# A change to a kernel

A Trainium2 kernel in raw Bass. Each change is traced through the code before it is run; then its result is given, and at the end why.

## The inputs

From the reference program:

~~~python
kernel_name = 'mk_flamingo_gated_d2_seqx_r8_2a051a'
~~~

The reference program's inputs, by name, type and shape:

~~~text
x: float32 [64, 128, 128]
ctx_1024: float32 [64, 77, 128]
mask_BxS2_bf1: bool [64, 77]
g_xattn: float32 [2]
g_ffn: float32 [2]
L0_xattn_Wq: float32 [128, 1024]
L0_xattn_Wk: float32 [128, 1024]
L0_xattn_Wv: float32 [128, 1024]
L0_xattn_Wo: float32 [1024, 128]
L0_xattn_bo: float32 [128]
L0_ffn_W_in: float32 [128, 512]
L0_ffn_b_in: float32 [512]
L0_ffn_W_out: float32 [512, 128]
L0_ffn_b_out: float32 [128]
L1_xattn_Wq: float32 [1024, 128]
L1_xattn_Wkv: float32 [2048, 128]
L1_xattn_Wout: float32 [128, 1024]
L1_xattn_b_out: float32 [128]
L1_ffn_W_fc: float32 [512, 128]
L1_ffn_W_proj: float32 [128, 512]
~~~

## The kernel

This version passes the check below. Parts that the changes do not touch are left out, as marked.

~~~python
from contextlib import ExitStack
import concourse.bass as bass
import concourse.mybir as mybir
F32 = mybir.dt.float32
F32R = mybir.dt.float32r
BF16 = mybir.dt.bfloat16
U8 = mybir.dt.uint8
ALU = mybir.AluOpType
ACT = mybir.ActivationFunctionType
X_AXIS = mybir.AxisListType.X
BATCH, QUERIES, KEYS, CH = 64, 128, 77, 128
HEADS, HEAD_DIM, FF = 16, 64, 512
INNER = HEADS * HEAD_DIM
GROUP = 4
GROUPS = BATCH // GROUP
PAIR = 2 * GROUP
HK = HEADS * KEYS
CHUNKS = -(-HK // 128)
LAST = HK - 128 * (CHUNKS - 1)
# ... lines 20 to 23 left out
TILE_KEYS = 16
TILES = -(-KEYS // TILE_KEYS)
TAIL = KEYS - TILE_KEYS * (TILES - 1)
# ... lines 27 to 33 left out
FC = FF // 128
# ... lines 35 to 38 left out
STEPS, BETA, THRESHOLD = 5, 0.9, 1.0
RANGE, SCALE = 4, 3
def wait(engine, sem, value):
    if not isinstance(value, int) or value > 0:
        engine.wait_ge(sem, value)
def settle(engine, p):
    engine.wait_ge(p["const"], 4)
def keep_busy(nc, p, bank, count):
    for _ in range(count):
        nc.tensor.matmul(bank, p["ident"][:, :], p["ident"][:, :], start=True, stop=True)
# ... lines 49 to 60 left out
def load_x(sp, p, w, g):
    wait(sp, p["x_in"][g % 4], 16 * (g // 4))
    rows = slice(g * GROUP, (g + 1) * GROUP)
    sp.dma_start(p["X"][:, rows, :], w["x"][rows].rearrange("b q d -> q b d")).then_inc(p["x_in"][g % 4], 16)
def context_buffers(nc, s, layer):
    c = {"C": s.enter_context(nc.sbuf_tensor(f"C_{layer}", [KEYPAD, CTX, GROUP, CH], F32)),
         "Chi": s.enter_context(nc.sbuf_tensor(f"Chi_{layer}", [128, CTX, KEYCOLS], F32R)),
         "Clo": s.enter_context(nc.sbuf_tensor(f"Clo_{layer}", [128, CTX, KEYCOLS], F32R)),
         "Vhi": s.enter_context(nc.sbuf_tensor(f"Vhi_{layer}", [128, 2, OCTET], F32R)),
         "Vlo": s.enter_context(nc.sbuf_tensor(f"Vlo_{layer}", [128, 2, OCTET], F32R))}
# ... lines 71 to 77 left out
def turn_context(nc, p, c, bank, g):
    for b in range(GROUP):
        last = nc.tensor.transpose(bank[:, b * KEYPAD:(b + 1) * KEYPAD], c["C"][0:KEYPAD, g % CTX, b, :],
# ... lines 81 to 84 left out
def context_hi(nc, c, bank, g):
    nc.scalar.activation(by_key(c["Chi"][:, g % CTX, :], KEYS), by_key(bank, KEYPAD), ACT.Copy).then_inc(c["chi_out"], 1)
def context_lo(nc, c, bank, g):
    nc.vector.tensor_tensor(by_key(c["Clo"][:, g % CTX, :], KEYS), by_key(bank, KEYPAD),
                            by_key(c["Chi"][:, g % CTX, :], KEYS).bitcast(F32), ALU.subtract).then_inc(c["clo_out"], 1)
# ... lines 90 to 94 left out
        rows = by_key(whole[:, g % CTX, :], KEYS).bitcast(F32)
# ... lines 96 to 103 left out
def places(n, half, odd):
    return slice(8 * half + odd, 8 * half + 8, 2) if n == 0 else slice(2 * odd + half, HEADS, 4)
def fold_weights(nc, p, layer, w, loaded, ctx, ctx_dram):
    turn = "v" if "v" in w["turn"] else "o"
    with ExitStack() as tmp:
# ... lines 109 to 111 left out
        gcol = tmp.enter_context(nc.sbuf_tensor(f"gcol{layer}", [128, 1], F32))
# ... lines 113 to 120 left out
        sem = {n: tmp.enter_context(nc.semaphore(f"{n}_{layer}")) for n in
# ... lines 122 to 145 left out
        def _(pool):
            if layer == 0:
                nc.gpsimd.memset(p["ident"][:, :], 0.0).then_inc(p["const"], 1)
                nc.gpsimd.memset(p["identb"][:, :], 0.0).then_inc(p["const"], 1)
# ... lines 150 to 153 left out
                for m in (p["ident"], p["identb"]):
# ... lines 155 to 159 left out
        def _(pe):
            pe.wait_ge(p["const"], 4)
            spare = ctx_banks[1][:, 0:128]
            if layer == 0:
                keep_busy(nc, p, spare, 14)
# ... lines 165 to 171 left out
            keep_busy(nc, p, spare, 6 if layer == 0 else 2)
            for n in "vo":
                pe.wait_ge(loaded[n], 16)
            for half in range(2):
                pe.wait_ge(sem["turned_out"], half + 1)
                for j in range(4):
                    for odd in range(2):
                        rows = slice(64 * odd, 64 * odd + 64)
# ... lines 180 to 182 left out
            if layer == 1:
                keep_busy(nc, p, spare, 6)
# ... lines 185 to 187 left out
            keep_busy(nc, p, turn_banks[0][:, 0, :], 10)
        @block.scalar
        def _(act):
            act.dma_start(gcol[:, :], w["gate"].partition_broadcast(128)).then_inc(sem["params_in"], 16)
            act.dma_start(borow[:, :], w["bias"].partition_broadcast(128)).then_inc(sem["params_in"], 16)
            for half in range(2):
                act.wait_ge(sem["turned"], half + 1)
                nc.scalar.activation(heads_first[:, 4 * half:4 * half + 4, :], turn_banks[half][:, :, :],
                                     ACT.Copy).then_inc(sem["turned_out"], 1)
            for half in range(2):
                act.wait_ge(sem["folded"], half + 1)
                for odd in range(2):
                    nc.scalar.activation(p["Bhi"][:, places(1, half, odd), :], banks[2 * half + odd][:, :, :],
                                         ACT.Copy).then_inc(sem["hi_done"], 1)
# ... lines 202 to 206 left out
            nc.scalar.activation(p["gate"][:, :], gcol[:, :], ACT.Tanh).then_inc(sem["gate_done"], 1)
        @block.vector
        def _(dve):
            for i in range(CTX):
                nc.vector.memset(ctx["C"][:, i, :, :], 0.0).then_inc(sem["padded"], 1)
            if layer == 1:
                dve.wait_ge(m_in, 16)
                nc.vector.tensor_scalar(MB[:, :, :], M8[:, :].unsqueeze(1).to_broadcast([BATCH, HEADS, KEYS]),
                                        MASKED, -MASKED, ALU.mult, ALU.add).then_inc(bias_made, 1)
            for half in range(2):
# ... lines 217 to 220 left out
                for odd in range(2):
                    dve.wait_ge(sem["hi_done"], 2 * half + odd + 1)
                    heads = places(1, half, odd)
                    nc.vector.tensor_tensor(p["Blo"][:, heads, :], banks[2 * half + odd][:, :, :],
                                            p["Bhi"][:, heads, :].bitcast(F32), ALU.subtract).then_inc(sem["lo_done"], 1)
            dve.wait_ge(sem["gate_done"], 1)
            dve.wait_ge(sem["params_in"], 32)
            nc.vector.tensor_scalar(p["gbias"][:, :], borow[:, :], p["gate"][:, 0:1], None, ALU.mult)
def spiking_buffers(nc, s, G, ST, ctx):
# ... lines 230 to 232 left out
        rows = G[:, half, :, :, :].rearrange("p b h k -> p (b h k)")
        return rows[:, FC * 512 * i:FC * 512 * (i + 1)].rearrange("p (c n) -> p c n", n=512)
    d = {"R": [hidden(1, i) for i in range(2)], "R2": [hidden(0, i) for i in range(2)],
# ... lines 236 to 241 left out
def centre_rows(nc, p, d, rows):
    return nc.gpsimd.tensor_tensor(d["XC"], p["X"][:, rows, :], p["mv"][:, rows, 0:1].to_broadcast([128, GROUP, CH]),
                                   ALU.subtract).then_inc(d["xc_done"], 1)
def normalise_rows(nc, p, d, rows):
    return nc.gpsimd.tensor_tensor(d["XN"], d["XC"], p["rs"][:, rows].unsqueeze(2).to_broadcast([128, GROUP, CH]),
                                   ALU.mult).then_inc(d["xn_done"], 1)
def turn_rows(nc, p, d, bank):
    for b in range(GROUP):
        last = nc.tensor.transpose(bank[:, 128 * b:128 * b + 128], d["XN"][:, b, :], p["ident"][:, :])
    last.then_inc(d["xt_turned"], 1)
def up_chunk(nc, d, w, out, half, c):
    f = slice(128 * c, 128 * c + 128)
# ... lines 254 to 258 left out
def attention(nc, p, layer, ctx, G, ST, ctx_dram, w, loaded, ffn=None, early=None, spiking=None):
    with ExitStack() as s:
        def sb(name, shape, dt=F32):
            return s.enter_context(nc.sbuf_tensor(f"{name}_{layer}", shape, dt))
        def ps(name, shape):
            return s.enter_context(nc.psum_tensor(f"{name}_{layer}", shape, F32))
        def sem(name):
            handle = s.enter_context(nc.semaphore(f"{name}_{layer}"))
            if layer == 0:
                p["spent"].append(handle.num)
            return handle
# ... lines 270 to 283 left out
        RC = sb("RC", [128, 2, HEADS])
# ... lines 285 to 334 left out
        def probabilities(t, n):
# ... lines 336 to 338 left out
            if n < 2:
                e = e.rearrange("p h (t k) -> p t h k", k=TILE_KEYS)
                out = out.rearrange("p (t h k) -> p t h k", h=HEADS, k=TILE_KEYS)
                scale = RC[:, t % 2, :].unsqueeze(1).unsqueeze(3).to_broadcast([128, 2, HEADS, TILE_KEYS])
            else:
                out = out.rearrange("p (h k) -> p h k", k=TAIL)
                scale = RC[:, t % 2, :].unsqueeze(2).to_broadcast([128, HEADS, TAIL])
            return out, e, scale
# ... lines 347 to 349 left out
        def _(sp):
# ... lines 351 to 355 left out
            def fetch(t):
# ... lines 357 to 360 left out
                wait(sp, out_ready, t - VRING + 1)
# ... lines 362 to 405 left out
        def _(pe):
# ... lines 407 to 413 left out
            def make_keys(bank, g, head):
                out, hi, lo = bank[:, 0:KEYCOLS], Chi[:, g % CTX, :], Clo[:, g % CTX, :]
# ... lines 416 to 418 left out
            def make_values(bank, v):
                octet, t, q = v // BLOCKS, v % BLOCKS // QUARTERS, v % QUARTERS
                rows = tile_rows(t)
                out = bank[0:rows, :]
# ... lines 423 to 427 left out
            def turn_weight(n, half):
                step = 2 * "qk".index(n) + half
                pe.wait_ge(loaded[n], 16)
                wait(pe, w_turned_out, step - 1)
# ... lines 432 to 435 left out
            def fold(half):
# ... lines 437 to 441 left out
                for j in range(4):
                    for odd in range(2):
                        rows = slice(64 * odd, 64 * odd + 64)
# ... lines 445 to 452 left out
            for n in range(BLOCKS):
                wait(pe, first_out[n % 2], n // 2 - 1)
# ... lines 455 to 468 left out
            for n in range(BLOCKS, FIRST):
                wait(pe, first_out[n % 2], n // 2 - 1)
# ... lines 471 to 475 left out
            def begin_spiking(t):
                def turn_early(g, bank):
                    pe.wait_ge(early["xn_done"], g + 1)
                    turn_rows(nc, p, early, bank)
                def up(g, c, bank):
                    pe.wait_ge(early["xlo_out"], g + 1)
                    up_chunk(nc, early, spiking, bank[:, :], g % 2, c)
# ... lines 483 to 503 left out
            def slot(t):
# ... lines 505 to 508 left out
                def produce(j):
                    if j < len(todo):
                        kind, which = todo[j]
                        m = MADE[t] + j
                        wait(pe, made_out, m - 1)
# ... lines 514 to 522 left out
                def scores(u):
                    if not cur:
                        return
                    if u == 0 and b == 0:
                        pe.wait_ge(xt_out, group + 1)
                        wait(pe, made_out, MADE[t])
                    wait(pe, shifted, (t - 1) * 3 + u + 1)
# ... lines 530 to 539 left out
                def turn_probs(n):
# ... lines 541 to 543 left out
                    if n < 2:
                        wait(pe, p_out, (t - 1) * 3 + n - 1 if n else (t - 1) * 3)
# ... lines 546 to 556 left out
                def weigh(n):
# ... lines 558 to 560 left out
                    if n == 0:
                        wait(pe, x_done, t - 1)
# ... lines 563 to 576 left out
                if b == 2 and nxt:
                    wait(pe, x_done, t - 1)
                    turn_x(group + 1)
                if b == 3 and cur and group + CTX < GROUPS:
                    wait(pe, x_done, t - 1)
# ... lines 582 to 589 left out
                if layer == 0 and t == 17:
                    pe.wait_ge(x_done, t - 1)
                    pe.wait_ge(f_step, ROUNDED)
                    for c in range(FC):
                        last = nc.tensor.transpose(pO[:, 64 * c:64 * c + 64].bitcast(BF16), WQ[:, c, :], p["identb"][:, :])
# ... lines 595 to 600 left out
                if layer == 0 and not cur:
                    keep_busy(nc, p, pP[0][:, 0:128], 8)
# ... lines 603 to 616 left out
                if not todo:
# ... lines 618 to 621 left out
                    if not cur:
                        keep_busy(nc, p, pP[0][:, 0:128], 12)
# ... lines 624 to 631 left out
        def _(act):
            def x_out(g):
                act.wait_ge(xt_turned, g + 1)
                nc.scalar.activation(XT[:, g % 2, :, :].rearrange("p b q -> p (b q)"), pO[:, :],
                                     ACT.Copy).then_inc(xt_out, 1)
            def keys_out(bank, g, head):
                return nc.scalar.activation(G[0:live, g % 2, :, head, :],
                                            bank[0:live, 0:KEYCOLS].rearrange("p (b k) -> p b k", k=KEYS), ACT.Copy)
            def values_out(bank, v):
                rows = tile_rows(v % BLOCKS // QUARTERS)
                wait(act, sent[v % RING], 16 * (v // RING))
                return nc.scalar.activation(ST[0:rows, v % RING, :], bank[0:rows, :], ACT.Copy)
            def weight_out(n, half):
                act.wait_ge(w_turned, 2 * "qk".index(n) + half + 1)
                nc.scalar.activation(hd[n][:, 4 * half:4 * half + 4, :], pT[half][:, :, :], ACT.Copy).then_inc(w_turned_out, 1)
            def fold_hi(half):
                act.wait_ge(folded, half + 1)
                for odd in range(2):
                    nc.scalar.activation(p["Ahi"][:, places(0, half, odd), :], fold_banks[half][odd], ACT.Copy,
                                         scale=HEAD_DIM ** -0.5).then_inc(ahi_out, 1)
# ... lines 652 to 667 left out
            def early_hi(g, bank):
                act.wait_ge(early["xt_turned"], g + 1)
                nc.scalar.activation(early["Xhi"][g % 2], bank[:, :], ACT.Copy).then_inc(early["xhi_out"], 1)
            def early_hidden(chunks):
                for g, c, bank in chunks:
                    act.wait_ge(sent[c], 16 * sends(OCTETS * BLOCKS, c))
                    wait(act, early["square_done"], (g - 1) * FC + c + 1)
                    act.wait_ge(early["up_ready"], g * FC + c + 1)
                    nc.scalar.activation(ST[:, c, :], bank[:, :], ACT.Relu).then_inc(early["relu_done"], 1)
                for g, c, bank in chunks:
# ... lines 678 to 680 left out
            def slot(t):
# ... lines 682 to 685 left out
                def produced(j):
                    if j < len(todo):
                        kind, which = todo[j]
                        m = MADE[t] + j
                        if b == 0 and j == 0:
                            wait(act, score_ready, t * 3)
# ... lines 692 to 702 left out
                def probs_out(n):
                    if prev:
# ... lines 705 to 707 left out
                        if n == 0:
                            wait(act, out_ready, t - 1)
                        nc.scalar.activation(PT[0:rows, c0:c1, :], pT[n % 2][0:rows, 0:c1 - c0, :],
                                             ACT.Copy).then_inc(p_out, 1)
# ... lines 712 to 721 left out
                if layer == 0 and t == 5:
                    act.wait_ge(f_turned, 1)
                    nc.scalar.activation(WT[:, :, :].rearrange("p c n -> p (c n)"), pO[:, :], ACT.Copy).then_inc(f_copied, 1)
                if layer == 0 and t == 17:
                    act.wait_ge(f_back, 1)
                    nc.scalar.activation(ffn["WIN"][:, :], pO[:, 0:FF // 2].bitcast(BF16), ACT.Copy).then_inc(f_done, 1)
# ... lines 728 to 761 left out
        def _(dve):
            def statistics(g):
                if layer == 0:
                    dve.wait_ge(p["x_in"][g % 4], 16 * (g // 4 + 1))
                for b in range(GROUP):
                    last = nc.vector.bn_stats(BN[:, b, :], p["X"][:, g * GROUP + b, :])
# ... lines 768 to 773 left out
                wait(dve, rs_done, g)
                nc.vector.tensor_scalar(VE[:, :], MV[:, :, 1], EPS, None, ALU.add).then_inc(ve_done, 1)
            def normalise(g):
                dve.wait_ge(rs_done, g + 1)
                wait(dve, xt_turned, g)
                for b in range(GROUP):
                    last = nc.vector.tensor_scalar(XN[:, b, 0:live], p["X"][:, g * GROUP + b, 0:live], MV[:, b, 0:1],
                                                   RS[:, b:b + 1], ALU.subtract, ALU.mult)
                last.then_inc(xn_done, 1)
            def statistics_after(n, first, stop):
                rows = slice(first, stop)
                for t in range(first, stop):
                    last = nc.vector.bn_stats(BN[:, t % GROUP, :], p["X"][:, t, :])
# ... lines 787 to 791 left out
                if layer == 0:
                    nc.vector.tensor_reduce(p["rowmax"][:, rows], p["X"][:, rows, :], X_AXIS, ALU.max)
                dve.wait_ge(mv2_done, n + 1)
                nc.vector.tensor_scalar(p["rs"][:, rows], p["mv"][:, rows, 1], EPS, None, ALU.add).then_inc(ve2_done, 1)
                if layer == 0:
                    nc.vector.tensor_reduce(p["rowmin"][:, rows], p["X"][:, rows, :], X_AXIS, ALU.min)
            if layer == 1:
                nc.vector.memset(XN[:, :, live:CH], 1.0).then_inc(one_done, 1)
            def fold_lo(half):
                for odd in range(2):
                    dve.wait_ge(ahi_out, 2 * half + odd + 1)
                    heads = places(0, half, odd)
                    nc.vector.scalar_tensor_tensor(
                        out=p["Alo"][:, heads, :], in0=fold_banks[half][odd], scalar=HEAD_DIM ** -0.5,
                        in1=p["Ahi"][:, heads, :].bitcast(F32), op0=ALU.mult, op1=ALU.subtract).then_inc(alo_out, 1)
            for n in range(1, BLOCKS, 2):
                dve.wait_ge(first_made, n + 1)
                rows = tile_rows(n // QUARTERS)
                wait(dve, sent[n % RING], 16 * (n // RING))
# ... lines 811 to 827 left out
            def normalise_last(n):
# ... lines 829 to 831 left out
                out, e, scale = probabilities(t, n)
                nc.vector.tensor_tensor(out, e, scale, ALU.mult).then_inc(last_ready, 1)
            def largest_weights():
# ... lines 835 to 844 left out
                nc.vector.tensor_scalar(SC[:, :, :], SC[:, :, :], 127.0, None, ALU.mult).then_inc(f_step, 1)
            def round_weights():
# ... lines 847 to 849 left out
                for c in range(FC):
                    nc.vector.tensor_scalar(WOUT[:, c, :], WOUT[:, c, :], SC[:, 1, c:c + 1], ROUND, ALU.mult, ALU.add)
                for c in range(FC):
                    nc.vector.tensor_scalar(WT[:, c, :], WT[:, c, :], SC[:, 0, c:c + 1], ROUND, ALU.mult, ALU.add)
                nc.vector.drain()
                nc.vector.tensor_scalar(WQ[:, :, :], WT[:, :, :], ROUND, None, ALU.subtract).then_inc(f_step, 1)
            def scale_weights():
                WOUT, inv = ffn["WOUT"], ffn["inv"]
                for c in range(FC):
                    nc.vector.tensor_scalar(WOUT[:, c, :], WOUT[:, c, :], ROUND, inv[:, 1, c:c + 1],
                                            ALU.subtract, ALU.mult)
            def early_lo(g, bank):
                dve.wait_ge(early["xhi_out"], g + 1)
                nc.vector.tensor_tensor(early["Xlo"][g % 2], bank[:, :], early["Xhi"][g % 2].bitcast(F32),
                                        ALU.subtract).then_inc(early["xlo_out"], 1)
            def slot(t):
# ... lines 866 to 875 left out
                def shift(u):
                    if cur:
                        h0, h1 = UNITS[u]
                        if u == 0:
                            wait(dve, prob_ready, (t - 1) * 3)
                        dve.wait_ge(max_done, t * 3 + u + 1)
                        nc.vector.tensor_tensor(E[t % 2][:, h0:h1, :],
                                                pS[u][:, 0:(h1 - h0) * KEYS].rearrange("p (h k) -> p h k", k=KEYS),
                                                MX[:, h0:h1].unsqueeze(2).to_broadcast([128, h1 - h0, KEYS]),
                                                ALU.subtract).then_inc(shifted, 1)
                def residual(n):
                    dve.wait_ge(out_ready, n + 1)
                    dve.wait_ge(xb_done, n // GROUP + 1)
                    row = p["X"][:, n, :]
                    nc.vector.scalar_tensor_tensor(out=row, in0=pO[:, 0:CH], scalar=p["gate"][:, 0:1], in1=row,
                                                   op0=ALU.mult, op1=ALU.add).then_inc(x_done, 1)
# ... lines 892 to 913 left out
                if cur:
                    parts = UNITS if t >= BATCH - GROUP else [(0, HEADS)]
                    for n, (h0, h1) in enumerate(parts):
                        dve.wait_ge(exp_done, t * 3 + (n + 1 if len(parts) == 3 else 3))
                        last = nc.vector.tensor_reduce(SM[:, h0:h1], E[t % 2][:, h0:h1, :], X_AXIS, ALU.add)
# ... lines 919 to 943 left out
        def _(pool):
            def inverse_deviation(g):
                pool.wait_ge(ve_done, g + 1)
                wait(pool, xn_done, g)
                nc.gpsimd.tensor_tensor(RS[:, :], VE[:, :], p["half"][:, 0:GROUP], ALU.pow).then_inc(rs_done, 1)
            def add_bias(g):
                pool.wait_ge(xn_done, g + 1)
                rows = p["X"][:, g * GROUP:(g + 1) * GROUP, :]
                nc.gpsimd.tensor_tensor(rows, rows, p["gbias"][:, :].unsqueeze(1).to_broadcast([128, GROUP, CH]),
                                        ALU.add).then_inc(xb_done, 1)
            def normalise(t, n):
                out, e, scale = probabilities(t, n)
                nc.gpsimd.tensor_tensor(out, e, scale, ALU.mult).then_inc(prob_ready, 1)
            def early_rows(g):
                rows = slice(g * GROUP, (g + 1) * GROUP)
# ... lines 959 to 961 left out
                wait(pool, early["xn_done"], g)
                centre_rows(nc, p, early, rows)
                pool.wait_ge(early["xc_done"], g + 1)
                wait(pool, early["xt_turned"], g)
                normalise_rows(nc, p, early, rows)
            def deviation_after(g):
                rows = slice(g * GROUP, (g + 1) * GROUP)
# ... lines 969 to 972 left out
            if layer == 1:
                pool.wait_ge(loaded["q"], 16)
                body = hd["q"][:, :, 0:CH - 1]
                nc.gpsimd.tensor_tensor(body, body, hd["q"][:, :, CH - 1:CH].to_broadcast([128, INNER_CHUNKS, CH - 1]),
                                        ALU.subtract).then_inc(centred, 1)
# ... lines 978 to 981 left out
            for t in range(BATCH):
# ... lines 983 to 988 left out
                if b == 3 and group + CTX < GROUPS:
                    later = (group + CTX) // 2
                    wait(pool, made, MADE[PAIR * (later - 2)])
                    tile_context(nc, pool, ctx, group + CTX)
                if t < BATCH - 1:
                    pool.wait_ge(recip_done, t + 1)
                    wait(pool, p_turned, (t - 1) * 3)
# ... lines 996 to 1004 left out
def quantised_ffn(nc, p, w, next_w, next_loaded, spiking):
    with ExitStack() as s:
        def sb(name, shape, dt=F32):
            return s.enter_context(nc.sbuf_tensor(name, shape, dt))
        def sem(name):
            return s.enter_context(nc.semaphore("f0_" + name))
# ... lines 1011 to 1021 left out
        gate = sb("gate_f0", [128, 1])
# ... lines 1023 to 1037 left out
        pU = [s.enter_context(nc.psum_tensor(f"u_pu{i}", [128, 512], F32)) for i in range(FC)]
        pF = s.enter_context(nc.psum_tensor("pF", [128, 512], F32))
        pP = s.enter_context(nc.psum_tensor("pP", [128, 512], F32))
        pD = pU[0:2]
# ... lines 1042 to 1050 left out
        def _(sp):
            sp.dma_start(gcol[:, :], w["gate"].partition_broadcast(128)).then_inc(gate_in, 16)
# ... lines 1053 to 1059 left out
        def _(pool):
            def normalise(g):
                half, rows = g % 2, slice(g * GROUP, (g + 1) * GROUP)
                if g >= 2:
                    pool.wait_ge(xq_ready, g - 1)
                nc.gpsimd.tensor_tensor(XN[half], p["X"][:, rows, :], p["mv"][:, rows, 0:1].to_broadcast([128, GROUP, CH]),
                                        ALU.subtract).then_inc(centred, 1)
                pool.wait_ge(centred, g + 1)
                nc.gpsimd.tensor_tensor(XN[half], XN[half], p["rs"][:, rows].unsqueeze(2).to_broadcast([128, GROUP, CH]),
                                        ALU.mult).then_inc(xn_ready, 1)
# ... lines 1070 to 1074 left out
            for g in range(GROUPS):
                rows = p["X"][:, g * GROUP:(g + 1) * GROUP, :]
                nc.gpsimd.tensor_tensor(rows, rows, gbias[:, :].unsqueeze(1).to_broadcast([128, GROUP, CH]),
                                        ALU.add).then_inc(biased, 1)
        @block.tensor
        def _(pe):
# ... lines 1081 to 1089 left out
            keep_busy(nc, p, spare, 9)
            pe.wait_ge(step_, RANGE)
            across(0)
            keep_busy(nc, p, spare, 4)
            turn(0)
            for g in range(GROUPS):
# ... lines 1096 to 1099 left out
                for c in range(FC):
                    wait(pe, gelu_done, g * FC + c - FC + 1)
                    f = slice(128 * c, 128 * c + 128)
                    nc.tensor.matmul(pU[c][:, :], WIN[:, f], HI[g % 2], start=True, stop=False)
                    nc.tensor.matmul(pU[c][:, :], WIN[:, f], LO[g % 2], start=False, stop=True).then_inc(up_ready, 1)
                if g == 1:
                    pe.wait_ge(raw_in, 32)
                    for c in range(FC):
                        n = slice(128 * c, 128 * c + 128)
# ... lines 1109 to 1112 left out
            keep_busy(nc, p, spare, 19)
            pe.wait_ge(step_, RANGE + SCALE + 1)
            across(1)
            keep_busy(nc, p, spare, 12)
            for g in range(GROUPS):
# ... lines 1118 to 1121 left out
                for b in range(GROUP):
                    if g == 0:
                        pe.wait_ge(hq_ready, b + 1)
                    n = slice(128 * b, 128 * b + 128)
# ... lines 1126 to 1130 left out
        def _(act):
            def high(g):
# ... lines 1133 to 1135 left out
                nc.scalar.activation(HI[g % 2], pX[g % 2][:, :], ACT.Copy, bias=-ROUND).then_inc(hi_out, 1)
            act.wait_ge(gate_in, 16)
            nc.scalar.activation(gate[:, :], gcol[:, :], ACT.Tanh).then_inc(tanh, 1)
# ... lines 1139 to 1142 left out
            for g in range(GROUPS):
                if g + 1 < GROUPS:
                    high(g + 1)
                for c in range(FC):
                    act.wait_ge(up_ready, g * FC + c + 1)
                    nc.scalar.activation(HID[:, g, c, :], pU[c][:, :], ACT.Gelu, bias=b_in[:, c:c + 1],
                                         scale=in_scale[:, c:c + 1]).then_inc(gelu_done, 1)
            act.wait_ge(raw_turned, 1)
            nc.scalar.activation(spiking["Fhi"][:, :], pF[:, :], ACT.Copy).then_inc(fhi_out, 1)
            nc.scalar.activation(spiking["WP"][:, :, :].rearrange("p c d -> p (c d)"), pP[:, :], ACT.Copy)
        @block.vector
        def _(dve):
# ... lines 1155 to 1159 left out
            def scale_from(s):
                done(nc.vector.tensor_reduce(s[:, 1:2], pX[0][:, 0:128], X_AXIS, ALU.max))
                done(nc.vector.tensor_scalar(s[:, 1:2], s[:, 1:2], 1e-8, 1.0 / 32767.0, ALU.max, ALU.mult))
                done(nc.vector.reciprocal(s[:, 0:1], s[:, 1:2]))
            def quantise(g):
                dve.wait_ge(xn_ready, g + 1)
                wait(dve, xq_turned, g - 1)
                nc.vector.tensor_scalar(XQ[g % 2], XN[g % 2], sx[:, 0:1], ROUND, ALU.mult, ALU.add).then_inc(xq_ready, 1)
            def low(g):
# ... lines 1169 to 1171 left out
                nc.vector.scalar_tensor_tensor(out=LO[g % 2], in0=pX[g % 2][:, :], scalar=ROUND, in1=HI[g % 2],
                                               op0=ALU.subtract, op1=ALU.subtract).then_inc(lo_out, 1)
# ... lines 1174 to 1177 left out
            nc.vector.tensor_tensor(up[:, :], p["rowmax"][:, :], p["mv"][:, :, 0], ALU.subtract)
            done(nc.vector.tensor_tensor(down[:, :], p["mv"][:, :, 0], p["rowmin"][:, :], ALU.subtract))
            done(nc.vector.tensor_tensor(up[:, :], up[:, :], down[:, :], ALU.max))
            done(nc.vector.tensor_tensor(up[:, :], up[:, :], p["rs"][:, :], ALU.mult))
# ... lines 1182 to 1185 left out
            nc.vector.tensor_scalar(in_scale[:, :], inv[:, 0, :], sx[:, 1:2], None, ALU.mult).then_inc(scaled, 1)
# ... lines 1187 to 1190 left out
            nc.vector.tensor_scalar(gbias[:, :], brow[:, :], gate[:, 0:1], None, ALU.mult).then_inc(gbias_made, 1)
# ... lines 1192 to 1207 left out
            for b in range(GROUP):
                n = slice(128 * b, 128 * b + 128)
                nc.vector.tensor_scalar(HQ[0][:, :, n], HID[:, 0, :, n], sh[:, 0:1], ROUND,
                                        ALU.mult, ALU.add).then_inc(added, 1)
                dve.wait_ge(added, b + 2)
                nc.vector.tensor_scalar(HQ[0][:, :, n], HQ[0][:, :, n], ROUND, None, ALU.subtract).then_inc(hq_ready, 1)
            def quantise_hidden(g):
                if g >= 2:
                    dve.wait_ge(down_ready, g - 1)
                nc.vector.tensor_scalar(HQ[g % 2][:, :, :], HID[:, g, :, :], sh[:, 0:1], ROUND,
                                        ALU.mult, ALU.add).then_inc(added, 1)
                dve.wait_ge(added, GROUP + g + 1)
                nc.vector.tensor_scalar(HQ[g % 2][:, :, :], HQ[g % 2][:, :, :], ROUND, None,
                                        ALU.subtract).then_inc(hq_ready, 1)
            def residual(g):
                dve.wait_ge(down_ready, g + 1)
                dve.wait_ge(biased, g + 1)
                rows = p["X"][:, g * GROUP:(g + 1) * GROUP, :].rearrange("p b d -> p (b d)")
                nc.vector.scalar_tensor_tensor(out=rows, in0=pD[g % 2][:, :], scalar=small[:, 0:1], in1=rows,
                                               op0=ALU.mult, op1=ALU.add).then_inc(x_done, 1)
            quantise_hidden(1)
            done(nc.vector.tensor_scalar(small[:, :], sh[:, 1:2], gate[:, 0:1], None, ALU.mult))
            for g in range(2, GROUPS):
                residual(g - 2)
                quantise_hidden(g)
            residual(GROUPS - 2)
            dve.wait_ge(fhi_out, 1)
            nc.vector.tensor_tensor(spiking["Flo"][:, :], pF[:, :], spiking["Fhi"][:, :].bitcast(F32), ALU.subtract)
            residual(GROUPS - 1)
def spiking_ffn(nc, p, w, out_dram, d):
    with ExitStack() as s:
        def sb(name, shape, dt=F32):
            return s.enter_context(nc.sbuf_tensor("s_" + name, shape, dt))
        def ps(name, shape):
            return s.enter_context(nc.psum_tensor("s_" + name, shape, F32))
        def sem(name):
            return s.enter_context(nc.semaphore("s_" + name))
        Fhi, Flo, WP = w["Fhi"], w["Flo"], w["WP"]
        gcol, gate = sb("gcol", [128, 1]), sb("gate", [128, 1])
        Xhi, Xlo, R, R2 = (d[n] for n in ("Xhi", "Xlo", "R", "R2"))
        Y = [sb(f"Y{i}", [128, 512]) for i in range(2)]
        LEAK = [sb(f"LEAK{i}", [128, 512]) for i in range(2)]
        MEM = [sb(f"MEM{i}", [128, 512]) for i in range(2)]
        SPK = sb("SPK", [128, 2, STEPS, 512], BF16)
        O = [sb(f"O{i}", [128, GROUP, CH]) for i in range(2)]
        pX = ps("pX", [128, 512])
        pU = [ps(f"pU{i}", [128, 512]) for i in range(FC)]
        pY = [ps(f"pY{i}", [128, 512]) for i in range(2)]
        pC = ps("pC", [128, 512])
        in_gate, tanh = sem("in_gate"), sem("tanh")
        xc_done, xn_done, xt_turned, xhi_out, xlo_out, up_ready, relu_done, square_done = (d[n] for n in (
            "xc_done", "xn_done", "xt_turned", "xhi_out", "xlo_out", "up_ready", "relu_done", "square_done"))
# ... lines 1260 to 1265 stand in the diff
        AHEAD = 4
        LOOPED = (GROUPS - AHEAD) // 2
        def run(engine, step):
            for half in range(2):
                step(half, half, 0)
            with engine.Fori(1, LOOPED) as i:
                for half in range(2):
                    step(i * 2 + half, half, i)
# ... lines 1274 to 1279 stand in the diff
        def _(sp):
# ... lines 1281 to 1287 stand in the diff
            for half in range(2):
                sp.wait_ge(stored[half], 16 * (GROUPS // 2))
        @block.tensor
        def _(pe):
            def turn(g):
                pe.wait_ge(xn_done, g + 1)
                wait(pe, xlo_out, g)
                turn_rows(nc, p, d, pX)
            def up(g, half):
                pe.wait_ge(xhi_out, g + 1)
                pe.wait_ge(xlo_out, g + 1)
                for c in range(FC):
                    wait(pe, relu_done, g * FC + (c + 1 - FC))
                    up_chunk(nc, d, w, pU[c][:, :], half, c)
            def down(g, half, i):
                pe.wait_ge(square_done, (g + 1) * FC)
                if has(g, -2):
                    pe.wait_ge(leaked[half], i * LATER)
                    pe.wait_ge(y_out, g - 1)
                for b in range(GROUP):
                    for c in range(FC):
                        last = nc.tensor.matmul(pY[half][:, 128 * b:128 * b + 128],
                                                R2[half][:, c, 128 * b:128 * b + 128], WP[:, c, :],
# ... lines 1311 to 1320 stand in the diff
                down(g, half, i)
                if has(g, -2):
                    count(g + (-2), half, i + (-1))
                if has(g, 2):
                    up(g + 2, half)
                if has(g, 3):
                    turn(g + 3)
            run(pe, step)
            keep_busy(nc, p, pU[0][:, 0:128], 18)
            count(GROUPS - 2, 0, GROUPS // 2 - 1)
            keep_busy(nc, p, pU[0][:, 0:128], 16)
            count(GROUPS - 1, 1, GROUPS // 2 - 1)
        @block.scalar
        def _(act):
            def x_hi(g, half):
                act.wait_ge(xt_turned, g + 1)
                if has(g, -2):
                    act.wait_ge(up_ready, (g - 1) * FC)
                nc.scalar.activation(Xhi[half][:, :], pX[:, :], ACT.Copy).then_inc(xhi_out, 1)
            def hidden(g, half):
                for c in range(FC + 1):
                    if c < FC:
                        act.wait_ge(up_ready, g * FC + (c + 1))
                        if c == 0 and has(g, -2):
                            act.wait_ge(square_done, (g - 1) * FC)
                        nc.scalar.activation(R[half][:, c, :], pU[c][:, :], ACT.Relu).then_inc(relu_done, 1)
                    if c > 0:
                        act.wait_ge(relu_done, g * FC + c)
                        if c == 1 and has(g, -2):
                            act.wait_ge(y_ready, g - 1)
                        nc.scalar.activation(R2[half][:, c - 1, :], R[half][:, c - 1, :],
                                             ACT.Square).then_inc(square_done, 1)
            act.wait_ge(in_gate, 16)
            nc.scalar.activation(gate[:, :], gcol[:, :], ACT.Tanh).then_inc(tanh, 1)
            def step(g, half, i):
                act.wait_ge(y_ready, g + 1)
                if has(g, -2):
                    act.wait_ge(spiked[half], i * STEPS + (1 - STEPS))
                    act.wait_ge(leaked[half], i * LATER + (1 - LATER))
                nc.scalar.activation(Y[half][:, :], pY[half][:, :], ACT.Copy).then_inc(y_out, 1)
                if has(g, 2):
                    hidden(g + 2, half)
# ... lines 1363 to 1368 stand in the diff
                dve.wait_ge(xhi_out, g + 1)
                if has(g, -2):
                    dve.wait_ge(up_ready, (g - 1) * FC)
                nc.vector.tensor_tensor(Xlo[half][:, :], pX[:, :], Xhi[half][:, :].bitcast(F32),
                                        ALU.subtract).then_inc(xlo_out, 1)
            def stage(g, half, i, k):
                if k == 0:
                    dve.wait_ge(y_out, g + 1)
                    mem = Y[half]
                else:
                    dve.wait_ge(mem_done[half], i * LATER + k)
                    mem = MEM[half]
                if k < LATER:
                    nc.vector.scalar_tensor_tensor(out=LEAK[half][:, :], in0=mem[:, :], scalar=BETA,
                                                   in1=pY[half][:, :], op0=ALU.mult, op1=ALU.add
                                                   ).then_inc(leaked[half], 1)
                if k == 0 and has(g, -2):
                    dve.wait_ge(counted, g - 1)
                nc.vector.tensor_scalar(SPK[:, half, k, :], mem[:, :], THRESHOLD, None, ALU.is_gt
                                        ).then_inc(spiked[half], 1)
            def store(g, half, i):
                dve.wait_ge(counted, g + 1)
                if has(g, -2):
                    dve.wait_ge(stored[half], i * 16)
                nc.vector.scalar_tensor_tensor(
                    out=O[half][:, :, :].rearrange("p b d -> p (b d)"), in0=pC[:, :], scalar=gate[:, 0:1],
# ... lines 1395 to 1403 stand in the diff
                if has(g, -2):
                    store(g + (-2), half, i + (-1))
                stage(g, half, i, 1)
                if has(g, -1):
                    stage(g + (-1), 1 - half, before, 4)
                stage(g, half, i, 2)
# ... lines 1410 to 1420 stand in the diff
                wait(pool, xn_done, g)
                centre_rows(nc, p, d, bass.ds(g * GROUP, GROUP))
            def normalise(g):
                pool.wait_ge(xc_done, g + 1)
                wait(pool, xt_turned, g)
                normalise_rows(nc, p, d, bass.ds(g * GROUP, GROUP))
            def reset(g, half, i, k):
                pool.wait_ge(leaked[half], i * LATER + (k + 1))
                pool.wait_ge(spiked[half], i * STEPS + (k + 1))
                nc.gpsimd.tensor_tensor(MEM[half][:, :], LEAK[half][:, :], SPK[:, half, k, :],
                                        ALU.subtract).then_inc(mem_done[half], 1)
            centre(3)
            normalise(3)
            last_rows = slice(BATCH - GROUP, BATCH)
            nc.gpsimd.tensor_tensor(p["rs"][:, last_rows], p["rs"][:, last_rows], p["half"][:, 0:GROUP], ALU.pow
                                    ).then_inc(last_rs, 1)
# ... lines 1437 to 1442 stand in the diff
                reset(g, half, i, 1)
                if has(g, 4):
                    centre(g + 4)
                reset(g, half, i, 2)
# ... lines 1447 to 1453 stand in the diff
            return s.enter_context(nc.sbuf_tensor(name, shape, dt))
        p = {
            "X": sb("X", [128, BATCH, CH]), "ident": sb("ident", [128, 128]), "identb": sb("identb", [128, 128], BF16),
            "ones": sb("ones", [1, 128]), "tick": sb("tick", [128, 1]), "rs": sb("rs_after", [128, BATCH]), "onesb": sb("onesb", [1, 128], BF16), "half": sb("half", [128, GROUP]),
            "gate": sb("gate", [128, 1]), "gbias": sb("gbias", [128, CH]), "mv": sb("mv", [128, BATCH, 2]),
            "rowmax": sb("rowmax", [128, BATCH]), "rowmin": sb("rowmin", [128, BATCH]),
            "x_in": [s.enter_context(nc.semaphore(f"x_in{c}")) for c in range(4)],
            "stored": [s.enter_context(nc.semaphore(f"stored{i}")) for i in range(2)],
            "const": s.enter_context(nc.semaphore("const")),
        }
        p["work"] = sb("work", [128, 4 * INNER])
        w = ({"q": a["L0_xattn_Wq"], "k": a["L0_xattn_Wk"], "v": a["L0_xattn_Wv"], "o": a["L0_xattn_Wo"],
              "turn": "qkv", "bias": a["L0_xattn_bo"], "gate": a["g_xattn"][0:1], "x": a["x"]},
             {"q": a["L1_xattn_Wq"], "k": a["L1_xattn_Wkv"][0:INNER], "v": a["L1_xattn_Wkv"][INNER:2 * INNER],
              "o": a["L1_xattn_Wout"], "turn": "o", "bias": a["L1_xattn_b_out"], "gate": a["g_xattn"][1:2],
              "mask": a["mask_BxS2_bf1"]})
        loaded = [{n: s.enter_context(nc.semaphore(f"w_{n}_{layer}")) for n in "qkvo"} for layer in range(2)]
        p["spent"] = []
        p["bias"] = nc.dram_tensor("bias", (BATCH, HK), F32, kind="Internal").ap()
        p["bias_sent"] = s.enter_context(nc.semaphore("bias_sent"))
        p["values"] = nc.dram_tensor("values", (2, TILES, HEADS // 2, 128, 2 * CH), F32, kind="Internal").ap()
        def folded(layer, ffn=None, spiking=None):
            with ExitStack() as f:
                for n in ("Ahi", "Alo", "Bhi", "Blo"):
                    p[n] = f.enter_context(nc.sbuf_tensor(f"{n}{layer}", [128, HEADS, 128], F32R))
                ctx = context_buffers(nc, f, layer)
                fold_weights(nc, p, layer, w[layer], loaded[layer], ctx, a["ctx_1024"])
                G = f.enter_context(nc.sbuf_tensor(f"G_{layer}", [128, 2, GROUP, HEADS, KEYS], F32))
                ST = f.enter_context(nc.sbuf_tensor(f"ST_{layer}", [128, RING, 512], F32))
                early = spiking_buffers(nc, f, G, ST, ctx) if layer == 1 else None
                attention(nc, p, layer, ctx, G, ST, a["ctx_1024"], w[layer], loaded[layer], ffn, early, spiking)
                if layer == 1:
                    spiking_ffn(nc, p, spiking, out, early)
        spiking = {"W_fc": a["L1_ffn_W_fc"], "W_proj": a["L1_ffn_W_proj"], "gate": a["g_ffn"][1:2],
                   "Fhi": sb("Fhi", [128, FF], F32R), "Flo": sb("Flo", [128, FF], F32R),
                   "WP": sb("WP", [128, FC, CH])}
        with ExitStack() as f:
            ffn = {"W_in": a["L0_ffn_W_in"], "b_in": a["L0_ffn_b_in"], "W_out": a["L0_ffn_W_out"],
                   "b_out": a["L0_ffn_b_out"], "gate": a["g_ffn"][0:1],
                   "WIN": f.enter_context(nc.sbuf_tensor("WIN", [128, FF], BF16)),
                   "WOUT": f.enter_context(nc.sbuf_tensor("WOUT", [128, FC, CH], F32)),
                   "inv": f.enter_context(nc.sbuf_tensor("inv", [128, 2, FC], F32))}
# ... lines 1496 to 1515 left out
~~~

## The check

Each version is built for the chip and then run in the instruction-level simulator with its race detector on. The run must end, and the outputs must be finite and agree with the reference within bounds. A version can fail by a data race, a semaphore race, a deadlock, NaN or inf, wrong values, a read of memory that it has not written, or a refusal by the build. The simulator fills memory that was never written with NaN and refuses most reads of bytes that still belong to an earlier tile.

## Change 1, to the kernel above

~~~diff
--- before.py
+++ after.py
@@ -1260,6 +1260,9 @@
         y_ready, y_out, o_ready = (sem(n) for n in ("y_ready", "y_out", "o_ready"))
         leaked, mem_done, spiked = ([sem(f"{n}{i}") for i in range(2)] for n in ("leaked", "mem_done", "spiked"))
         counted, last_rs = sem("counted"), sem("last_rs")
+        gate_ready, turned_done, weighted, o_late, o_last = (sem(n) for n in (
+            "gate_ready", "turned_done", "weighted", "o_late", "o_last"))
+        LAST = GROUPS - 1
         stored = p["stored"]
         block = s.enter_context(nc.Block())
         LATER = STEPS - 1
@@ -1274,6 +1277,8 @@
             for i in range(LOOPED, GROUPS // 2):
                 for half in range(2):
                     step(2 * i + half, half, i)
+        def count_bank(g):
+            return pU[g - (LAST - 1)] if isinstance(g, int) and g >= LAST - 1 else pC
         def has(g, n):
             return not isinstance(g, int) or 0 <= g + n < GROUPS
         @block.sync
@@ -1281,7 +1286,13 @@
             sp.dma_start(gcol[:, :], w["gate"].partition_broadcast(128)).then_inc(in_gate, 16)
             def step(g, half, i):
                 settle(sp, p)
-                sp.wait_ge(o_ready, g + 1)
+                if isinstance(g, int) and g >= LAST - 2:
+                    if g == LAST:
+                        sp.wait_ge(o_last, 1)
+                    else:
+                        sp.wait_ge(o_late, g - (LAST - 3))
+                else:
+                    sp.wait_ge(o_ready, g + 1)
                 sp.dma_start(out_dram[bass.ds(g * GROUP, GROUP)].rearrange("b q d -> q b d"),
                              O[half][:, :, :]).then_inc(stored[half], 16)
             run(sp, step)
@@ -1311,10 +1322,14 @@
                                                 start=c == 0, stop=c == FC - 1)
                 last.then_inc(y_ready, 1)
             def count(g, half, i):
-                wait(pe, o_ready, g)
-                pe.wait_ge(spiked[half], (i + 1) * STEPS)
+                bank = count_bank(g)
+                if not (isinstance(g, int) and g >= LAST - 1):
+                    wait(pe, o_ready, g)
+                    pe.wait_ge(spiked[half], (i + 1) * STEPS)
                 for k in range(STEPS):
-                    last = nc.tensor.matmul(pC[:, :], p["identb"][:, :], SPK[:, half, k, :], start=k == 0,
+                    if isinstance(g, int) and g >= LAST - 1:
+                        pe.wait_ge(spiked[half], i * STEPS + k + 1)
+                    last = nc.tensor.matmul(bank[:, :], p["identb"][:, :], SPK[:, half, k, :], start=k == 0,
                                             stop=k == LATER)
                 last.then_inc(counted, 1)
             def step(g, half, i):
@@ -1363,6 +1378,11 @@
                 if has(g, 3):
                     x_hi(g + 3, 1 - half)
             run(act, step)
+            act.wait_ge(gate_ready, 1)
+            for g in (LAST - 2, LAST - 1):
+                act.wait_ge(counted, g + 1)
+                nc.scalar.activation(R[0][:, g - (LAST - 2), :], count_bank(g)[:, :], ACT.Copy,
+                                     scale=gate[:, 0:1]).then_inc(weighted, 1)
         @block.vector
         def _(dve):
             def x_lo(g, half):
@@ -1395,9 +1415,34 @@
                     in1=p["X"][:, bass.ds(g * GROUP, GROUP), :].rearrange("p b d -> p (b d)"),
                     op0=ALU.mult, op1=ALU.add).then_inc(o_ready, 1)
             dve.wait_ge(tanh, 1)
-            nc.vector.tensor_scalar(gate[:, :], gate[:, :], 1.0 / STEPS, None, ALU.mult)
+            nc.vector.tensor_scalar(gate[:, :], gate[:, :], 1.0 / STEPS, None, ALU.mult).then_inc(gate_ready, 1)
+            def turned_stage(k):
+                i, src, out = LAST // 2, (MEM[1] if k % 2 else Y[1]), (Y[1] if k % 2 else MEM[1])
+                sign, compare = (-1.0, ALU.is_lt) if k else (1.0, ALU.is_gt)
+                if k == 0:
+                    dve.wait_ge(y_out, GROUPS)
+                else:
+                    dve.wait_ge(turned_done, k)
+                if k < LATER:
+                    nc.vector.scalar_tensor_tensor(out=LEAK[1][:, :], in0=src[:, :], scalar=sign * BETA, in1=pY[1][:, :],
+                                                   op0=ALU.mult, op1=ALU.add).then_inc(leaked[1], 1)
+                if k == 0:
+                    dve.wait_ge(counted, LAST - 1)
+                nc.vector.tensor_scalar(SPK[:, 1, k, :], src[:, :], sign * THRESHOLD, None, compare).then_inc(spiked[1], 1)
+                if k < LATER:
+                    dve.wait_ge(leaked[1], i * LATER + k + 1)
+                    nc.vector.scalar_tensor_tensor(out=out[:, :], in0=src[:, :], scalar=sign * THRESHOLD, in1=LEAK[1][:, :],
+                                                   op0=compare, op1=ALU.subtract).then_inc(turned_done, 1)
             def step(g, half, i):
                 before = i if half else i + (-1)
+                if isinstance(g, int) and g == LAST:
+                    turned_stage(0)
+                    stage(LAST - 1, 0, i, 3)
+                    turned_stage(1)
+                    stage(LAST - 1, 0, i, 4)
+                    for k in range(2, STEPS):
+                        turned_stage(k)
+                    return
                 stage(g, half, i, 0)
                 if has(g, -1):
                     stage(g + (-1), 1 - half, before, 3)
@@ -1410,11 +1455,12 @@
                 if has(g, 3):
                     x_lo(g + 3, 1 - half)
             run(dve, step)
-            last = GROUPS // 2 - 1
-            stage(GROUPS - 1, 1, last, 3)
-            stage(GROUPS - 1, 1, last, 4)
-            store(GROUPS - 2, 0, last)
-            store(GROUPS - 1, 1, last)
+            dve.wait_ge(counted, GROUPS)
+            dve.wait_ge(stored[1], 16 * (GROUPS // 2 - 1))
+            nc.vector.scalar_tensor_tensor(
+                out=O[1][:, :, :].rearrange("p b d -> p (b d)"), in0=count_bank(LAST)[:, :], scalar=gate[:, 0:1],
+                in1=p["X"][:, LAST * GROUP:BATCH, :].rearrange("p b d -> p (b d)"),
+                op0=ALU.mult, op1=ALU.add).then_inc(o_last, 1)
         @block.gpsimd
         def _(pool):
             def centre(g):
@@ -1437,6 +1483,9 @@
             pool.wait_ge(last_rs, 1)
             def step(g, half, i):
                 before = i if half else i + (-1)
+                if isinstance(g, int) and g == LAST:
+                    reset(LAST - 1, 0, i, 3)
+                    return
                 reset(g, half, i, 0)
                 if has(g, -1):
                     reset(g + (-1), 1 - half, before, 3)
@@ -1447,7 +1496,12 @@
                 if has(g, 4):
                     normalise(g + 4)
             run(pool, step)
-            reset(GROUPS - 1, 1, GROUPS // 2 - 1, 3)
+            for g in (LAST - 2, LAST - 1):
+                half, rows = g % 2, slice(g * GROUP, (g + 1) * GROUP)
+                pool.wait_ge(weighted, g - (LAST - 3))
+                pool.wait_ge(stored[half], 16 * (g // 2))
+                nc.gpsimd.tensor_tensor(O[half][:, :, :].rearrange("p b d -> p (b d)"), R[0][:, g - (LAST - 2), :],
+                                        p["X"][:, rows, :].rearrange("p b d -> p (b d)"), ALU.add).then_inc(o_late, 1)
 def program(nc, a, out):
     with ExitStack() as s:
         def sb(name, shape, dt=F32):
~~~

### Trace

1. The hunks in order.
 - Semaphores: adds gate_ready, turned_done, weighted, o_late, o_last, and a local LAST = GROUPS - 1 = 15.
 - count_bank(g): pU[0] for g = 14, pU[1] for g = 15, otherwise pC.
 - SP step: g = 13, 14 wait o_late >= 1, 2; g = 15 waits o_last >= 1.
 - PE count: for g = 14, 15 the bank changes, the o_ready wait goes, and the spiked wait becomes one per k.
 - ACT tail: weighs counts of g = 13 (pC) and g = 14 (pU[0]) into R[0][:, 0, :] and R[0][:, 1, :].
 - DVE: gate_ready on the scaling, turned_stage for g = 15 with the sign turned and the values alternating between MEM[1] and Y[1], and a new tail.
 - Pool: step 15 is cut to one reset; the tail adds X into O for g = 13, 14.

2. Loop numbers. GROUPS = 64/4 = 16, LOOPED = (16 - 4)//2 = 6. `run` gives g = 0, 1, then Fori for g = 2..11 if its stop is exclusive, then static i = 6, 7 for g = 12..15. Static g reaches every special case, since `isinstance(g, int)` holds for 13, 14, 15. The local LAST is confined to `spiking_ffn`; the printed lines there use no module LAST.

3. The sign arithmetic. k = 0: src = Y, out = MEM, LEAK = BETA*Y + pY, spike = Y > 1, out = (Y > 1) - LEAK = -mem1. k = 1: src = MEM = -mem1, sign -1: LEAK = (-BETA)(-mem1) + pY, spike = (-mem1 < -1), out = Y = spike - LEAK = -mem2. k = 2: src = `MEM[1] if k % 2 else Y[1]` = Y, which holds -mem2. k = 3 reads MEM and writes Y; k = 4 reads Y. Ping-pong and sign agree. The original reset is LEAK - SPK, the exact negative. Spikes remain 0/1 in BF16. Values hold.

4. turned_stage ordering on DVE. The out write at k waits `leaked[1], i * LATER + k + 1` with i = 15//2 = 7, so 28 + k + 1. leaked[1] has 4 per earlier odd group, 7 of them (1, 3, .., 13) = 28, then k = 0 gives 29. The wait covers LEAK. Does the out write conflict with SPK's read of src? SPK reads src and out is the other buffer. At k = 1, out = Y[1]; Y was read by k = 0's LEAK, SPK and reset-like op. turned_done >= 1 is waited at k = 1 start, after the third op of k = 0 finished; the SPK read at k = 0 precedes that op in the DVE FIFO. A WAR with an earlier read on the same queue is of the kind the passing code already has, LEAK at k + 1 after reads by an op on the same engine. The LEAK rewrite at k = 1 comes after turned_done >= 1, so the reader of LEAK is complete.

5. k = 0's first writes. MEM[1] at k = 0 is last used by g = 13: stage 13's k = 3 and k = 4 read it on DVE during step g = 14 (`stage(g + (-1), 1 - half, before, 3)` and `4`), both before step 15 on the same queue. Pool last wrote MEM[1] in reset(13, 1, 6, 3), run in Pool step 14, and stage(13, 1, 6, 4) waits `mem_done[half], i * LATER + k` = 28 for it. LEAK[1] at k = 0 overwrites what Pool read in reset(13, .., 3); the same mem_done[1] >= 28 was met by stage 4 earlier on DVE. Both close there.

6. Y[1] write by ACT. Y[1] for g = 15 is written in ACT step 15, waiting y_ready 16, spiked[1] >= 7*5 - 4 = 31 and leaked[1] >= 28 - 3 = 25: stage 13 k = 0 in both. DVE waits y_out >= 16 before reading. Nothing else on ACT writes Y[1] afterwards. pY[1]: `down(15)` wrote it; DVE reads pY[1] until k = 3, and no later PE write touches it.

7. SPK[:, 1] WAR. k = 0 waits counted >= 14, so count(13) has finished reading SPK half 1. count(13) runs in PE step 15 after down(15): it waits `o_ready, g` = 13, that is stores 0..12, and spiked[1] >= (6 + 1)*5 = 35. Are stores 0..12 still issued? DVE step g stores g - 2: step 14 stores 12, while step 15 returns early, so store(13) is dropped. o_ready reaches 13: met. SP waits o_ready up to g + 1 = 13 for g = 12. Consistent.

8. PE order against DVE step 15. turned_stage(0) blocks at counted >= 14, and PE count(13) needs spiked[1] >= 35 from stage(13, .., 4) in DVE step 14 and o_ready 13 from store(12) in step 14. No cycle. store(12) waits counted >= 13: PE step 14's count(12), which needs spiked[0] >= 35, from stage(12, k = 4) in DVE step 13. Fine. Does step 14's order put store(12) after stage(14, 0)? Yes, and stage(14, 0) waits counted >= 13 as well; fine.

9. Stage 14 in DVE step 15 and Pool. stage(14, 0, 7, 3) waits mem_done[0] >= 28 + 3 = 31: resets k = 0, 1, 2 of g = 14 from Pool step 14. It emits leaked[0] = 32 and spiked[0] = 39. Pool step 15 runs reset(14, 0, 7, 3), waiting leaked[0] >= 32 and spiked[0] >= 39, giving mem_done[0] = 32, which stage(14, .., 4) awaits. Pool's step 15 skips resets of g = 15, whose work DVE now does; mem_done[1] stays 28 and no later wait needs more. centre and normalise with g + 4 lie beyond range.

10. PE tail: count(14, 0, 7) waits spiked[0] >= 36..40 per k. SPK is 0/1 in half 0, k; spiked value 36 + k is the SPK write of step k, incremented by the DVE in order. Bank pU[0]: `keep_busy(nc, p, pU[0][:, 0:128], 18)` precedes it on PE, start=True, then count starts with start=True over the whole 512 columns. ACT readers of pU[0]: `hidden(15)` Relu, run in ACT step 13; keep_busy overwriting pU[0] comes after PE down(15), which waited square_done >= 64, hence after all relus. Closed.

11. Next `keep_busy(nc, p, pU[0][:, 0:128], 16)` stands between count(14) and count(15). It was untouched by the diff, and pU[0] is now the bank count(14) wrote: `return pU[g - (LAST - 1)]` gives pU[0] for 14. Does the keep_busy really still name pU[0]? The unchanged context lines print `run(pe, step)`, `keep_busy(nc, p, pU[0][:, 0:128], 18)`, `count(GROUPS - 2, 0, ...)`, `keep_busy(nc, p, pU[0][:, 0:128], 16)`, `count(GROUPS - 1, 1, ...)`, and no hunk covers them. The PE lines lie between the hunk at 1311 and the hunk at 1363, so they stand as they are.

12. Effect. count(14) increments counted to 15; ACT waits `counted, g + 1` = 15 and then reads count_bank(14) = pU[0], all 512 columns. PE, with no wait between, goes on to 16 matmuls of ident into pU[0][:, 0:128] with start=True. They overwrite columns 0..127, batch row 0 of group 14, with ident.T @ ident, the identity. Nothing orders ACT's read against these writes: PE waits on neither weighted nor any ACT semaphore, and the next PE wait is spiked[1]. Under the Trainium skill's PSUM page, a TensorE write and a ScalarE read of one bank and quadrant at once is a collision.

13. Could the read be harmless by some order? No schedule saves it: the ACT read can begin only after counted = 15, while PE issues the first filler matmul directly behind. A read before the filler would leave PE unordered; a read after gives the identity in 128 columns. A race detector sees an unordered pair either way. The values would be wrong too in the likely order.

14. Remaining places. O for g = 13: Pool waits stored[1] >= 16*6, the store of group 11, fine. O[1] for g = 15 waits stored[1] >= 16*7, after the SP store of g = 13. R[0] slots are read last by Square for g = 14, finished before down(14). ACT reads pC for g = 13 after counted >= 14, and count(14) no longer writes pC. Pool operands are SBUF only: R, X, O. Bank pU[1] has its final relu earlier and no filler. gate is read by ACT after gate_ready 1. o_last and o_late are each incremented by one engine. These hold.

15. Weighing. Arithmetic, counts and semaphores are consistent, and the single fault is the unchanged 16-matmul filler into pU[0] after count(14) has been placed there and published. The detector should meet it as an unordered PE write against the ACT read of pU[0], a PSUM conflict, before any output comparison; wrong values in batch 56 would be the follow-on. The forecast is a data race.

Verdict before the run: it fails with a data race (chance of passing: 4 in 100).

### Result

The version failed with a data race.

~~~text
PsumBankConflict: PSUM bank conflict (core 0): Activation READ(s_pU0) and the earlier PE WRITE(s_pU0) both use PSUM bank 1, partitions 0-31, and nothing orders them: the earlier instruction is PE instruction #6997 and engine Activation is only synchronized with PE instructions through #6987.
Prior Instruction I-21445 :  PE Matmult out=[dt.float32@s_pU0_set:[[512, 128], [1, 128]]] in=[dt.float32@ident_set:[[128, 128], [1, 128]], dt.float32@ident_set:[[128, 128], [1, 128]]] start_tensor_calc=True stop_tensor_calc=True tile_size=(128, 128) tile_position=(0, 0) 
Current Instruction I-21670 : ACT Activation wait:S[s_counted]>=15 out=[dt.float32@G_1_set+5440:[[9856, 128], [1, 512]]] in=[dt.float32@s_pU0_set:[[512, 128], [1, 512]], 0, dt.float32@s_gate_set:[[1, 128], [1, 1]], 0] func=ActivationFunctionType.Copy  update:S[s_weighted]++1
~~~

## Trying a fix

Step 12 found it: the ACT read waits counted>=15, ordering it through PE #6987, while PE #6997, an `ident` matmul into s_pU0, lies beyond that. The 16-matmul filler needs a bank nobody reads afterwards; `pU[2]` qualifies, and needs no PE wait.

~~~diff
--- before.py
+++ after.py
@@ -1344,5 +1344,5 @@
             keep_busy(nc, p, pU[0][:, 0:128], 18)
             count(GROUPS - 2, 0, GROUPS // 2 - 1)
-            keep_busy(nc, p, pU[0][:, 0:128], 16)
+            keep_busy(nc, p, pU[2][:, 0:128], 16)
             count(GROUPS - 1, 1, GROUPS // 2 - 1)
         @block.scalar
~~~

After count(14) PE no longer touches `pU[0]`, so ACT reads finished sums. `pU[2]` was last read by the Relu of group 15, which `down(15)` covers with square_done >= 64; the tail never reads it. The 18-matmul filler may stay, since it precedes count(14) on PE. Semaphore counts do not move. The remaining risk is a fault in the turned stages or in the Pool tail that the first message hid; steps 3 to 9 and 14 argue against it. Chance of passing: 88 in 100.

The patched version passed the check.

The run confirms that the filler's bank was the only fault the check met, and the turned stages and the Pool tail pass with it; the patched version was not run on a chip. The patch cures the fault: it adds no wait and gives up no part of the change or overlap. The cause's "needs a bank nobody reads afterwards" asks too much: `pU[1]` is read later, but count(15) first rewrites it whole with start=True.

## Why change 1 failed

The Trainium skill's PSUM page gives the rule: two engines that touch one bank and quadrant need ordering between them. Before the change both last counts went to pC and nothing read pU[0] after the relus, so the same filler was harmless. A chip can be harmed too: by that page an overlap raises `PSUM_COLLISION` and mostly corrupts the read, and a late read would find the identity in columns 0 to 127 (not run).

The trace in hindsight. The forecast was right, and steps 11 and 12 decided it.

One reason given in step 4 is false: in the passing kernel LEAK is read only by Pool's `reset`, not by an op on the engine that writes it, so LEAK at k + 1 is no precedent for a same-engine overwrite. The recounts agree: 28 + k + 1 for leaked[1], 36 to 40 for spiked[0], 31 and 32 for mem_done[0], 64 for square_done, 16*6 and 16*7 for stored[1].

Step 2 rests on a guess, "if its stop is exclusive", and without its precedent step 4 rests on queue order and the turned_done wait. The pass of the patched version fits the guess and the conclusion of step 4. The wrong values of steps 13 and 15 share the one cause, and the patched version's outputs agree with the reference within the bounds.

To carry over. When a change gives a live result to a PSUM bank that served as scratch, list every filler matmul still aimed at that bank and check that none is issued between the result's first matmul and a wait on its last reader.
